# A change to a kernel

A Trainium2 kernel in raw Bass. Each change is traced through the code before it is run; then its result is given, and at the end why.

## The inputs

The reference program's inputs, by name, type and shape:

~~~text
x: float32 [3125, 128]
src: int32 [103125]
dst: int32 [103125]
L0_gnn_Wl1: float32 [128, 128]
L0_gnn_bl1: float32 [128]
L0_gnn_Wr1: float32 [128, 128]
L0_gnn_Wl2: float32 [128, 128]
L0_gnn_bl2: float32 [128]
L0_gnn_Wr2: float32 [128, 128]
L1_gnn_W_self: float32 [128, 128]
L1_gnn_b_self: float32 [128]
L1_gnn_W_neigh: float32 [128, 128]
L1_gnn_b_neigh: float32 [128]
L2_gnn_W_neigh1: float32 [128, 128]
L2_gnn_W_self1: float32 [128, 128]
L2_gnn_b_self1: float32 [128]
L2_gnn_W_neigh2: float32 [128, 128]
L2_gnn_W_self2: float32 [128, 128]
L2_gnn_b_self2: float32 [128]
L2_gnn_W_neigh3: float32 [128, 128]
L2_gnn_W_self3: float32 [128, 128]
L2_gnn_b_self3: float32 [128]
L3_gnn_Wq: float32 [128, 128]
L3_gnn_bq: float32 [128]
L3_gnn_Wk: float32 [128, 128]
L3_gnn_bk: float32 [128]
L3_gnn_Wv: float32 [128, 128]
L3_gnn_bv: float32 [128]
L3_gnn_Wo: float32 [128, 128]
L3_gnn_bo: float32 [128]
L3_gnn_gamma1: float32 [128]
L3_gnn_beta1: float32 [128]
L3_gnn_gamma2: float32 [128]
L3_gnn_beta2: float32 [128]
~~~

## The kernel

This version passes the check below. Parts that the changes do not touch are left out, as marked.

~~~python
from contextlib import ExitStack
import concourse.bass as bass
from concourse import mybir
F32 = mybir.dt.float32
BF16 = mybir.dt.bfloat16
I32 = mybir.dt.int32
ALU = mybir.AluOpType
ACT = mybir.ActivationFunctionType
AX = mybir.AxisListType
ENG = mybir.EngineType
P = 128
N = 3125
E = 103125
D = 128
# ... lines 15 to 41 left out
AHEAD = 4
# ... lines 43 to 51 left out
LAG = {0: (0, 1, 0, 2), 1: (0, 1, 0, 3), 2: (1, 2, 3, 3), 3: (1, 2, 0, 2), 4: (0, 0, 0, 1), 5: (0, 0, 0, 1), 6: (0, 1, 0, 1)}
# ... lines 53 to 70 left out
    def slot(self, n=2):
        return self.c % n
    def count(self, engine, sem, held=None):
# ... lines 74 to 77 left out
    def landed(self, engine, sems, held=None):
# ... lines 79 to 86 left out
        self.engine, self.sem, self.steps, self.turned = engine, sem, 0, 0
# ... lines 88 to 95 left out
    def step(self, ins):
        self.start(ins)
        self.settle()
# ... lines 99 to 108 left out
        before = chain.steps
# ... lines 110 to 118 left out
        before = chain.steps
# ... lines 120 to 183 left out
def phase(nc, stack, tag="", clear=False):
    handles = []
    def sb(name, shape, dt=F32):
        return stack.enter_context(nc.sbuf_tensor(name + tag, shape, dt))
    def ps(name, n):
        return [stack.enter_context(nc.psum_tensor(f"{name}{i}{tag}", [P, 512], F32)) for i in range(n)]
    def sem(name):
        if not clear:
            return stack.enter_context(nc.semaphore(name + tag))
# ... lines 193 to 199 left out
    return sb, ps, sem
def build_counts(nc, t, v, counts):
# ... lines 202 to 204 left out
    with ExitStack() as ctx:
        sb, ps, sem = phase(nc, ctx, "_build", clear=True)
# ... lines 207 to 223 left out
        share = ps("share", 2 * GB)
# ... lines 225 to 252 left out
        consts, start_ready, keys_ready = sem("consts"), sem("start_ready"), sem("keys_ready")
# ... lines 254 to 265 left out
        def _(sp):
# ... lines 267 to 289 left out
        def _(pool):
# ... lines 291 to 295 left out
            nc.gpsimd.memset(one[:, :], 1.0).then_inc(consts, 1)
# ... lines 297 to 314 left out
            def either_over():
                chain.step(nc.gpsimd.tensor_tensor(col_over, col_over, pair_over[:, :], ALU.add))
            def edges_over():
                chain.step(nc.gpsimd.tensor_tensor(col_over, col_over, is_edge, ALU.mult))
            def any_fails():
                pool.wait_ge(flat_tested, 1)
                nc.gpsimd.tensor_tensor(test[:, 0, :], test[:, 0, :], col_over, ALU.add).then_inc(all_tested, 1)
# ... lines 322 to 337 left out
        def _(dve):
# ... lines 339 to 361 left out
            dve.wait_ge(consts, 1)
# ... lines 363 to 370 left out
            chain.step(nc.vector.scalar_tensor_tensor(key[:, :], src_tile[:, :], float(WP), pair_rel[:, :], ALU.mult, ALU.add))
            chain.step(nc.vector.tensor_copy(low_b, low[:, :]))
            nc.vector.tensor_scalar(key_b, key[:, :], float(-MID), None, ALU.add).then_inc(keys_ready, 1)
# ... lines 374 to 396 left out
            def turn(k, last=False, flag=False):
                for j in range(UB // GB):
# ... lines 399 to 403 left out
                    _, first = nc.values_load_multi_w_load_instructions(
                        pair_starts[:, :, bass.ds(k * (UB // 2) + j * (GB // 2), GB // 2), 0], engines=(ENG.DVE,), min_val=0,
                        max_val=NA - WP, skip_runtime_bounds_check_because="bounded above by the min, below by the node numbers")
                    for i in range(GB):
# ... lines 408 to 411 left out
                        nc.vector.tensor_tensor(window, share[GB * j + i][:, 0:KW].rearrange("p (t w) -> p t w", w=WP), window,
                                                ALU.add).then_inc(column_sums, 1)
# ... lines 414 to 427 left out
        def _(act):
            act.wait_ge(zero_ready, 1)
            nc.scalar.activation(zeros_act, zero[:, :].to_broadcast([P, ends[3] - ends[2]]), ACT.Copy).then_inc(act_zeroed, 1)
            act.wait_ge(consts, 1)
# ... lines 432 to 449 left out
            def step(g):
                two_squares(g + 1)
                one_hot(g)
                other_squares(g + 1)
# ... lines 454 to 463 left out
        def _(pe):
# ... lines 465 to 485 left out
def dense_layers(nc, t, v, counts, by_edge=False):
    RING = 4
    with ExitStack() as ctx:
        sb, ps, sem = phase(nc, ctx, "_by_edge" if by_edge else "", clear=by_edge)
# ... lines 490 to 514 left out
        z_bank, t_bank, d_bank = ps("z_bank", AHEAD), ps("t_bank", 2), ps("d_bank", 2)
# ... lines 516 to 520 left out
        consts = sem("pass_consts")
# ... lines 522 to 617 left out
                def step(dt):
                    first = dt.k is None and dt.c == 0
                    if not (p == 0 and dt.k is None and dt.c < 2):
                        load_next(p, dt)
                    if p and first:
                        sp.wait_ge(d_done, NT * p)
                        sp.wait_ge(s_ready, NT * p)
                        if p < 6:
                            load_weights(p + 1)
                    stage(lambda d: store_x(p, d), dt, LAG[p][0] + 1)
                    stage(lambda d: store_h(p, d), dt, LAG[p][1] + 1)
                    stage(lambda d: store(p, d), dt, min(LAG[p][3] + 2, PEELED - 1))
                    stage(lambda d: store_queries(p, d), dt, PEELED - 1)
# ... lines 631 to 637 left out
        def pool_passes(pool, passes):
            chain = pool_chain
            if 0 in passes:
# ... lines 641 to 643 left out
                nc.gpsimd.memset(inv_root[:, :], -0.5).then_inc(consts, 1)
                pool.wait_ge(consts, 1)
# ... lines 646 to 659 left out
            def deviation(p, dt):
                n = nth(ALL, p, dt)
                if p in X_IN:
                    k = nth(X_IN, p, dt)
                    (k + 1).count(pool, var_ready, held)
                    chain.step(nc.gpsimd.tensor_scalar(col(n, VE), col(n, MV.start + 1), EPS_LN, None, ALU.add))
# ... lines 666 to 671 left out
            def self_term(p, dt):
# ... lines 673 to 677 left out
                nc.gpsimd.tensor_tensor(s_out[:, n.slot(), 0:D], ys[:, n.slot(), D:2 * D], bias[p % 2][:, 0:D],
                                        ALU.add).then_inc(s_ready, 1)
            for p in passes:
                if p:
                    weights_landed(pool, p)
                if p == 2:
                    nc.gpsimd.tensor_tensor(bias[0][:, 0:D], bias[0][:, 0:D], bias[0][:, D:2 * D], ALU.add).then_inc(bias_summed, 1)
                    pool.wait_ge(bias_summed, 1)
                def step(dt):
                    new_x, norm, _, last = LAG[p]
                    if p < 6:
                        stage(lambda d: self_term(p, d), dt, last + 1)
                    stage(lambda d: h_norm(p, d), dt, norm)
                    stage(lambda d: deviation(p, d), dt, new_x)
                    stage(lambda d: sum_norm(p, d), dt, 0)
                over_tiles(chain, step, LAG[p][3] + 1)
        def tensor_passes(pe, passes):
            chain = pe_chain
            pe.wait_ge(consts, 1)
            def transpose(p, dt):
# ... lines 698 to 700 left out
                nc.tensor.transpose(t_bank[n.slot()][:, 0:P], h[:, n.slot(), :], v.ident[:, :]).then_inc(t_done, 1)
# ... lines 702 to 730 left out
            begun_sources = [[0] * AHEAD for _ in range(PASSES + 1)]
# ... lines 732 to 787 left out
                def step(dt):
                    if p and (dt.k is not None or dt.c < NT):
                        neighbour_sum(p, dt)
                        return
                    filling = dt.k is None and NT <= dt.c and 0 < p < 6 and not by_edge
                    if filling and dt.c == NT:
                        begin(p + 1, FILL[p][0])
                    stage(lambda d: transpose(p, d), dt, TURNED[p])
                    if filling:
                        begin(p + 1, FILL[p][1])
                    stage(lambda d: products(p, d), dt, TURNED[p])
                    if filling:
                        begin(p + 1, FILL[p][2])
                    if p == 0 and not by_edge:
                        stage(source_for_first_tiles, dt, PEELED - 1)
# ... lines 803 to 805 left out
        def scalar_passes(act, passes):
            chain = act_chain
            act.wait_ge(consts, 1)
# ... lines 809 to 812 left out
            def turned(p, dt):
# ... lines 814 to 816 left out
                nc.scalar.activation(hT[:, n.slot(), :], t_bank[n.slot()][:, 0:P], ACT.Copy).then_inc(hT_ready, 1)
# ... lines 818 to 886 left out
                def step(dt):
                    new_x, norm, log, last = LAG[p]
                    if p in (0, 1, 6):
                        stage(lambda d: turned(p, d), dt, TURNED[p])
                    stage(lambda d: log_map(p, d), dt, log)
                    if norm:
                        stage(lambda d: next_h(p, d), dt, norm)
                    stage(lambda d: tanh(p, d), dt, new_x)
                    if p not in (0, 1, 6):
                        stage(lambda d: turned(p, d), dt, TURNED[p])
                    stage(lambda d: second(p, d), dt, last)
                    stage(lambda d: sum_squares(p, d), dt, 0)
                    stage(lambda d: logs(p, d), dt, norm)
                    if p == 6:
                        stage(lambda d: query_part(p, d), dt, last + 2)
                    if not norm:
                        stage(lambda d: next_h(p, d), dt, norm)
                over_tiles(chain, step, LAG[p][3] + 2 * (p == 6))
        def vector_passes(dve, passes):
# ... lines 906 to 908 left out
            def new_out(p, dt):
                n = nth(ALL, p, dt)
                this = out[:, n.slot(), :]
                if p:
# ... lines 913 to 920 left out
                    nc.vector.tensor_reduce(z_sum[:, :], z[:, 0:YW].rearrange("p (k d) -> p d k", k=PARTS), AX.X,
                                            ALU.add).then_inc(z_read, 1)
# ... lines 923 to 926 left out
                    nc.vector.scalar_tensor_tensor(this, z_sum[:, :], inv_now, s_in[:, k.slot(), :], ALU.mult,
                                                   ALU.add).then_inc(out_ready, 1)
            def new_x(p, dt):
# ... lines 930 to 935 left out
                if p:
# ... lines 937 to 947 left out
                    if p == 6:
                        nc.vector.tensor_tensor(x_now, this, x_now, ALU.add).then_inc(x_ready, 1)
                    else:
                        nc.vector.scalar_tensor_tensor(x_now, this, col(n, FAC), x_now, ALU.mult, ALU.add).then_inc(x_ready, 1)
# ... lines 952 to 990 left out
            def biased(p, dt):
# ... lines 992 to 996 left out
                chain.step(nc.vector.tensor_tensor(qkv[:, dt.slot(), 0:2 * D], d_bank[n.slot()][:, 0:2 * D], bias[p % 2][:, :], ALU.add))
                nc.vector.tensor_tensor(qkv[:, dt.slot(), 2 * D:3 * D], d_bank[n.slot()][:, 2 * D:3 * D], bq, ALU.add).then_inc(qkv_ready, 1)
# ... lines 999 to 1024 left out
                def step(dt):
                    if p == 0:
                        input_step(dt)
                        return
                    x, norm, log, last = LAG[p]
                    stage(lambda d: log_factor(p, d), dt, log)
                    if norm > x:
                        stage(lambda d: norm_bias(p, d), dt, norm)
                    if x:
                        stage(lambda d: new_x(p, d), dt, x)
                    stage(lambda d: new_out(p, d), dt, 0)
                    stage(lambda d: log_argument(p, d), dt, norm)
                    if not x:
                        stage(lambda d: new_x(p, d), dt, x)
                    stage(lambda d: second(p, d), dt, last + 1 + 2 * (p == 6))
                    if p == 6:
                        stage(lambda d: biased(p, d), dt, last + 1)
                over_tiles(chain, step, LAG[p][3] + 1 + 2 * (p == 6))
        def run(passes):
            with nc.Block() as block:
                block.sync(lambda sp: sync_passes(sp, passes))
                block.gpsimd(lambda pool: pool_passes(pool, passes))
                block.tensor(lambda pe: tensor_passes(pe, passes))
                block.scalar(lambda act: scalar_passes(act, passes))
                block.vector(lambda dve: vector_passes(dve, passes))
        if not by_edge:
            run(ALL)
            return
        for p in ALL:
            if p:
                sum_by_edge(nc, t, v, counts, z_bank[0], y3[(p - 1) % 2], f"_{p}")
            run((p,))
def attention(nc, t, v, counts):
    RG = GS
    LEAD_OF_GATHERS = 3
# ... lines 1060 to 1065 stand in the diff
    with ExitStack() as ctx:
        room = Room(counts)
        sb, ps, sem = phase(nc, ctx)
        rows_kv = room.take("rows_kv", [P, RG, GC, 2 * D])
        rel_wide = room.take("rel_wide", [P, 2, GE], BF16)
        node_of_edge = room.take("spread", [P, 2, GE], BF16)
        pick = room.take("pick", [P, MR, GC, P])
        msg = room.take("msg", [P, MR, GC, TW])
        prod = room.take("prod", [P, WIDE])
        queries = room.take("queries", [P, 2, QN, D], BF16)
        shift = room.take("shift", [P, 2, P])
        total = room.take("total", [P, 2, TW])
        h_in, x_in = room.take("h_in", [P, 2, D]), room.take("x_in", [P, 2, D])
        h1, h2 = room.take("h1", [P, D]), room.take("h2", [P, 2, D])
        n2, n2T = room.take("n2", [P, D]), room.take("n2T", [P, D])
        out_sum, res = room.take("out_sum", [P, D]), room.take("res", [P, 2, D])
        src_cols = sb("a_src", [P, NC], I32)
        rel_cols = sb("a_rel", [P, NC])
        index = sb("a_index", [P, RG, GC], I32)
        score, clipped = sb("a_score", [P, 2, GC * H]), sb("a_clipped", [P, 2, GC * H])
        first_wide = sb("a_first", [P, LEAD + NG + 4], I32)
# ... lines 1087 to 1092 stand in the diff
        eps, inv_root = sb("a_eps", [P, 1]), sb("a_inv_root", [P, 1])
        query_lane, over = sb("a_query_lane", [P, 1]), sb("a_over", [P, 1])
        apart, one = sb("a_apart", [P, 2, GC * P], BF16), sb("a_one", [P, 1])
        wo = sb("a_wo", [P, D])
        gamma1, beta1 = sb("a_gamma1", [P, D]), sb("a_beta1", [P, D])
        gamma2, beta2 = sb("a_gamma2", [P, 1]), sb("a_beta2", [P, 1])
        bo, ones_row = sb("a_bo", [1, D]), sb("a_ones", [1, P])
        q_bank, acc_bank = ps("aq_bank", QB), ps("acc_bank", 2)
        (t_bank,), (c_bank,) = ps("at_bank", 1), ps("ac_bank", 1)
        src_ld, cols_ld, w_ld = sem("a_src_ld"), sem("a_cols_ld"), sem("a_w_ld")
        wide_ld, q_ld, h_ld, x_ld = ([sem(f"{n}{i}") for i in range(2)] for n in ("a_wide_ld", "a_q_ld", "a_h_ld", "a_x_ld"))
        out_st = sem("a_out_st")
        gathered = [sem(f"a_gathered{i}") for i in range(RG)]
        consts, lane_ready = sem("a_consts"), sem("a_lane")
        index_ready, spread_ready, shift_ready = sem("a_index"), sem("a_spread"), sem("a_shift")
        q_done, prod_done, sum_done, clip_done, exp_done = (sem(f"a_{n}") for n in ("q_done", "prod", "sum", "clip", "exp"))
        pick_done, msg_done, agg_done, acc_done, total_ready = (sem(f"a_{n}") for n in ("pick", "msg", "agg", "acc", "total"))
        h1_ready, var1, rstd1, var2, rstd2 = (sem(f"a_{n}") for n in ("h1", "var1", "rstd1", "var2", "rstd2"))
        n2_ready, t_done, n2T_ready, c_done, res_ready = (sem(f"a_{n}") for n in ("n2", "t_done", "n2T", "c_done", "res"))
        dve_steps, act_steps, pool_steps = sem("a_dve"), sem("a_act"), sem("a_pool")
        held = sem("a_held")
        block = ctx.enter_context(nc.Block())
        def steps_from(i, k=None):
            return Num(i, k, PAIR), Num(i // GS, k, 2), i % GS
        def sub(s):
            return s.k is not None or 0 <= s.c < NS
        def group(g):
            return g.k is not None or 0 <= g.c < NG
        def by_power(g):
            return g.k is None and g.c >= NG - 2
        def over_steps(step, chain=None, per_turn=0):
            for i in range(PAIR):
                step(*steps_from(i))
            def turn(k):
                for i in range(PAIR):
                    step(*steps_from(PAIR + i, k))
            turns = NG // 2 - 2
            if chain is None:
                return turn, turns
# ... lines 1132 to 1136 left out
        def _(sp):
# ... lines 1138 to 1140 left out
            def bases(pair, k=None):
                at = pair * 2 if k is None else k * 2 + pair * 2
                _, regs = nc.values_load_multi_w_load_instructions(
# ... lines 1144 to 1146 left out
                _, query_regs = nc.values_load_multi_w_load_instructions(
# ... lines 1148 to 1189 left out
            _, first_bases = nc.values_load_multi_w_load_instructions(
                v.query_bases[0:1, 0:QN], engines=(ENG.SP,), min_val=0, max_val=QLAST,
                skip_runtime_bounds_check_because="bounded above by the min, below by the node numbers")
            load_queries(Num(0), first_bases)
            sp.dma_start(wo[:, :], t["L3_gnn_Wo"]).then_inc(w_ld, 16)
            sp.dma_start(bo[:, :], t["L3_gnn_bo"].rearrange("(a n) -> a n", a=1)).then_inc(w_ld, 16)
            sp.dma_start(gamma1[:, :], t["L3_gnn_gamma1"].partition_broadcast(P)).then_inc(w_ld, 16)
            sp.dma_start(beta1[:, :], t["L3_gnn_beta1"].partition_broadcast(P)).then_inc(w_ld, 16)
            sp.dma_start(gamma2[:, :], t["L3_gnn_gamma2"].rearrange("(p a) -> p a", a=1)).then_inc(w_ld, 16)
            sp.dma_start(beta2[:, :], t["L3_gnn_beta2"].rearrange("(p a) -> p a", a=1)).then_inc(w_ld, 16)
            for i in range(2):
                turn(Num(i), regs, i)
            with sp.Fori(0, NG // 2 - 2) as k:
                regs = bases(1, k)
                for i in range(2):
                    turn(Num(2 + i, k, 2), regs, i)
            for p in range(NG // 2 - 1, NG // 2 + 1):
                regs = bases(p)
                for i in range(2):
                    turn(Num(2 * p + i), regs, i)
            sp.wait_ge(out_st, NG * 16 + 16)
        @block.gpsimd
        def _(pool):
            nc.gpsimd.iota(iota[:, :].bitcast(I32), [[1, P]], base=0, channel_multiplier=0).then_inc(consts, 1)
            pool.wait_ge(consts, 1)
            nc.gpsimd.tensor_copy(iota[:, :], iota[:, :].bitcast(I32)).then_inc(consts, 1)
            nc.gpsimd.memset(total[:, 1, :], 0.0).then_inc(consts, 1)
            nc.gpsimd.memset(ones_row[:, :], 1.0).then_inc(consts, 1)
            nc.gpsimd.memset(eps[:, :], EPS_LN).then_inc(consts, 1)
# ... lines 1219 to 1224 stand in the diff
                    (s - (RG - 1)).count(pool, msg_done, held)
                    (s - (LEAD_OF_GATHERS - 1)).count(pool, prod_done, held)
                    preloaded = s.k is None and s.c < RG - 1
                    for c in range(GC):
                        column = v.first_index[:, s.c * GC + c:s.c * GC + c + 1] if preloaded else index[:, j, c:c + 1]
                        nc.gpsimd.indirect_dma_start(rows_kv[:, j, c, :], None, v.kv,
                                                     bass.IndirectOffsetOnAxis(column, 0)).then_inc(gathered[j], 16)
            turn, turns = over_steps(step)
            with pool.Fori(0, turns) as k:
                turn(k)
            tail(step)
            chain = Chain(pool, pool_steps)
            chain.step(nc.gpsimd.memset(inv_root[:, :], -0.5))
            for g in range(NG - 2, NG):
                for i, (var, ready) in enumerate(((var1, rstd1), (var2, rstd2))):
                    pool.wait_ge(var, g + 1)
                    chain.step(nc.gpsimd.tensor_scalar(stat[:, i, LOG:LOG + 1], stat[:, i, MV.start + 1:MV.stop], EPS_LN, None, ALU.add))
                    nc.gpsimd.tensor_tensor(stat[:, i, RSTD:RSTD + 1], stat[:, i, LOG:LOG + 1], inv_root[:, :],
                                            ALU.pow).then_inc(ready, 1)
        @block.scalar
        def _(act):
            chain = Chain(act, act_steps)
            act.wait_ge(src_ld, 16)
            def stage_index(s, j):
                nc.scalar.activation(index[:, j, :], src_cols[:, bass.ds(s.value(GC), GC)], ACT.Copy).then_inc(index_ready, 1)
            act.wait_ge(consts, 6)
            def square(s, g, j):
# ... lines 1252 to 1268 left out
            def step(s, g, j):
                if group(g + 1):
                    squared = square(s + GS, g + 1, j)
                if sub(s):
                    (s + 1).count(act, clip_done)
                    (s - (MR - 1)).count(act, agg_done)
                    nc.scalar.activation(msg[:, s.slot(MR), :, D:TW], clipped[:, s.slot(), :].rearrange("p (c h) -> p c h", c=GC),
                                         ACT.Exp).then_inc(exp_done, 1)
                if sub(s + (RG - 1)):
                    stage_index(s + (RG - 1), (j - 1) % RG)
                if group(g + 1):
                    one_hot(s + GS, g + 1, j, squared)
                g1, g2 = g - 1, g - 2
                ending = g.k is None and g.c == NG
                if j == (0 if ending else 2) and group(g1):
                    (g1 + 1).count(act, acc_done)
                    (g1 - 1).count(act, h1_ready)
                    nc.scalar.activation(total[:, g1.slot(), :], acc_bank[g1.slot()][:, 0:TW], ACT.Copy).then_inc(total_ready, 1)
                if j == 0 and group(g2):
                    (g2 + 1).count(act, t_done)
                    g2.count(act, c_done)
                    nc.scalar.activation(n2T[:, :], t_bank[:, 0:P], ACT.Identity, bias=beta2[:, :], scale=gamma2[:, :]).then_inc(n2T_ready, 1)
                if j == 3 and group(g1) and not by_power(g1):
                    rstd(g1, 0, var1, rstd1)
                if j == 4 and group(g1) and not by_power(g1):
                    rstd(g1, 1, var2, rstd2)
            over_steps(step, chain, 4 + PAIR)
# ... lines 1296 to 1302 stand in the diff
                    (s + 1).count(pe, spread_ready)
                    if j == 0:
                        pe.wait_ge(q_ld[g.slot()], (g.c // 2 + 1) * 16 * QN * PARTS if g.k is None else
                                   g.k * (16 * QN * PARTS) + (g.c // 2 + 1) * 16 * QN * PARTS)
                    (s - (QB - 1)).count(pe, prod_done)
                    for c in range(GC):
                        ins = nc.tensor.matmul(q_bank[s.slot(QB)][:, c * P:c * P + P],
                                               node_of_edge[0:PARTS * QW, g.slot(), (j * GC + c) * P:(j * GC + c) * P + P],
                                               queries[0:PARTS * QW, g.slot(), j * QN // GS, :], start=True, stop=True)
                    ins.then_inc(q_done, 1)
            def step(s, g, j):
                spread(s + QUERIES_AHEAD, g + (j + QUERIES_AHEAD) // GS, (j + QUERIES_AHEAD) % GS)
                s2 = s - 2
                if sub(s2):
                    ga = g if j >= 2 else g - 1
                    if j == 2:
                        (ga - 1).count(pe, total_ready)
                    (s2 + 1).count(pe, msg_done)
                    (s2 + 1).count(pe, pick_done)
                    (s2 + 1).count(pe, exp_done)
                    for c in range(GC):
                        ins = nc.tensor.matmul(acc_bank[ga.slot()][:, 0:TW], pick[:, s2.slot(MR), c, :], msg[:, s2.slot(MR), c, :],
                                               start=j == 2 and c == 0, stop=False)
                    ins.then_inc(agg_done, 1)
                g1, g2 = g - 1, g - 2
                ending = g.k is None and g.c == NG
                if j == (0 if ending else 1) and group(g1):
                    (g1 + 1).count(pe, shift_ready)
                    g1.count(pe, total_ready)
                    nc.tensor.matmul(acc_bank[g1.slot()][:, 0:TW], shift[:, g1.slot(), :], total[:, (g1 - 1).slot(), :],
                                     start=False, stop=True).then_inc(acc_done, 1)
                if j == 0 and group(g2):
                    (g2 + 1).count(pe, n2_ready)
                    g2.count(pe, n2T_ready)
                    nc.tensor.transpose(t_bank[:, 0:P], n2[:, :], v.ident[:, :]).then_inc(t_done, 1)
                if j == 1 and group(g2):
                    (g2 + 1).count(pe, n2T_ready)
# ... lines 1340 to 1345 stand in the diff
            with pe.Fori(0, turns) as k:
                turn(k)
            tail(step)
        @block.vector
        def _(dve):
            chain = Chain(dve, dve_steps)
            dve.wait_ge(cols_ld, 32)
            dve.wait_ge(consts, 8)
            chain.step(nc.vector.tensor_copy(query_lane[:, :], v.lane[:, :]))
            for n in range(1, PARTS):
                chain.step(nc.vector.tensor_scalar(over[:, :], v.lane[:, :], float(n * QW), float(-QW), ALU.is_ge, ALU.mult))
                chain.step(nc.vector.tensor_tensor(query_lane[:, :], query_lane[:, :], over[:, :], ALU.add))
            chain.settle()
            dve.sem_inc(lane_ready, 1)
            chain.step(nc.vector.tensor_scalar(based[:, :], first_wide[:, :], float(LASTBASE), None, ALU.min))
            chain.step(nc.vector.tensor_tensor(shift_col[:, :], based[:, LEAD - 1:LEAD - 1 + NG], based[:, LEAD:LEAD + NG], ALU.subtract))
            chain.step(nc.vector.tensor_scalar(shift_col[:, :], shift_col[:, :], v.lane[:, :], None, ALU.add))
            def shift_nodes(g):
                (g - 1).count(dve, acc_done)
                nc.vector.tensor_tensor(shift[:, g.slot(), :], iota[:, :],
                                        shift_col[:, bass.ds(g.value(), 1)].to_broadcast([P, P]), ALU.is_equal).then_inc(shift_ready, 1)
            def attended(g):
                tot = total[:, g.slot(), :]
                (g + 1).count(dve, total_ready)
                chain.step(nc.vector.tensor_tensor(den[:, 0, :], tot[:, D:TW], thousandth[:, :].to_broadcast([P, H]), ALU.add))
                chain.step(nc.vector.reciprocal(den[:, 1, :], den[:, 0, :]))
                chain.step(nc.vector.tensor_tensor(h1[:, :].rearrange("p (h d) -> p h d", h=H), tot[:, 0:D].rearrange("p (h d) -> p h d", h=H),
                                                   den[:, 1, :].unsqueeze(2).to_broadcast([P, H, DH]), ALU.mult))
                g.landed(dve, h_ld)
                nc.vector.tensor_tensor(h1[:, :], h1[:, :], h_in[:, g.slot(), :], ALU.add).then_inc(h1_ready, 1)
# ... lines 1376 to 1378 left out
                nc.vector.bn_aggr(stat[:, 0, MV], stat[:, 0, BN]).then_inc(var1, 1)
            def normed(y, x, i):
                return nc.vector.scalar_tensor_tensor(y, x, stat[:, i, MV.start:MV.start + 1],
                                                      stat[:, i, RSTD:RSTD + 1].to_broadcast([P, D]), ALU.subtract, ALU.mult)
            def refine(i):
                var, root = stat[:, i, MV.start + 1:MV.stop], stat[:, i, RSTD:RSTD + 1]
                step_ = stat[:, i, LOG:LOG + 1]
                chain.step(nc.vector.scalar_tensor_tensor(step_, var, EPS_LN, root, ALU.add, ALU.mult))
                chain.step(nc.vector.scalar_tensor_tensor(step_, step_, -0.5, root, ALU.mult, ALU.mult))
                chain.step(nc.vector.scalar_tensor_tensor(root, step_, 1.5, root, ALU.add, ALU.mult))
            def first_norm(g):
                h2_now = h2[:, g.slot(), :]
                (g + 1).count(dve, rstd1)
                if not by_power(g):
                    refine(0)
                chain.step(normed(h2_now, h1[:, :], 0))
                chain.step(nc.vector.tensor_tensor(h2_now, h2_now, gamma1[:, :], ALU.mult))
                chain.step(nc.vector.tensor_tensor(h2_now, h2_now, beta1[:, :], ALU.add))
                chain.step(nc.vector.bn_stats(stat[:, 1, BN], h2_now))
                dve.sem_inc(held, 1)
                nc.vector.bn_aggr(stat[:, 1, MV], stat[:, 1, BN]).then_inc(var2, 1)
            def second_norm(g):
                (g + 1).count(dve, rstd2)
                if not by_power(g):
                    refine(1)
                g.count(dve, t_done)
                normed(n2[:, :], h2[:, g.slot(), :], 1).then_inc(n2_ready, 1)
            def result(g):
                (g + 1).count(dve, c_done)
                chain.step(nc.vector.scalar_tensor_tensor(out_sum[:, :], c_bank[:, 0:D], 0.0, h2[:, g.slot(), :], ALU.max, ALU.add))
                g.landed(dve, x_ld)
                dve.wait_ge(out_st, (g + 1).value(16))
                nc.vector.tensor_tensor(res[:, g.slot(), :], out_sum[:, :], x_in[:, g.slot(), :], ALU.add).then_inc(res_ready, 1)
            dve.wait_ge(w_ld, 96)
            dve.wait_ge(consts, 5)
            def step(s, g, j):
                s1 = s - 1
                if sub(s):
                    turn = (s.c // RG + 1) * 16 * GC
                    dve.wait_ge(gathered[j], turn if s.k is None else s.k * (PAIR // RG * 16 * GC) + turn)
                    (s + 1).count(dve, q_done)
                    nc.vector.tensor_tensor(prod[:, :].rearrange("p (c d) -> p c d", c=GC), q_bank[s.slot(QB)][:, :].rearrange("p (c d) -> p c d", c=GC),
                                            rows_kv[:, j, :, 0:D], ALU.mult).then_inc(prod_done, 1)
                    (s - (MR - 1)).count(dve, agg_done)
                    nc.vector.tensor_tensor(pick[:, s.slot(MR), :, :], rel_cols[:, bass.ds(s.value(GC), GC)].unsqueeze(2).to_broadcast([P, GC, P]),
                                            iota[:, :].unsqueeze(1).to_broadcast([P, GC, P]), ALU.is_equal).then_inc(pick_done, 1)
                    (s + 1).count(dve, prod_done)
                    nc.vector.tensor_reduce(score[:, s.slot(), :], prod[:, :].rearrange("p (n d) -> p n d", d=DH), AX.X,
                                            ALU.add).then_inc(sum_done, 1)
                if sub(s1):
                    (s1 + 1).count(dve, exp_done)
                    wide = msg[:, s1.slot(MR), :, :]
                    nc.vector.tensor_tensor(wide[:, :, 0:D].rearrange("p c (h d) -> p c h d", h=H),
                                            rows_kv[:, (j - 1) % RG, :, D:2 * D].rearrange("p c (h d) -> p c h d", h=H),
                                            wide[:, :, D:TW].unsqueeze(3).to_broadcast([P, GC, H, DH]), ALU.mult).then_inc(msg_done, 1)
                if sub(s):
                    (s + 1).count(dve, sum_done)
                    nc.vector.scalar_tensor_tensor(clipped[:, s.slot(), :], score[:, s.slot(), :], -5.0,
                                                   five[:, :].to_broadcast([P, GC * H]), ALU.max, ALU.min).then_inc(clip_done, 1)
                g1, g2 = g - 1, g - 2
                if j == 0 and group(g):
                    shift_nodes(g)
                ending = g.k is None and g.c == NG
                if j == (0 if ending else 3) and group(g1):
                    attended(g1)
                if j == (1 if ending else 2) and group(g2):
                    result(g2)
                if j == (2 if ending else 4) and group(g1):
                    first_norm(g1)
                if j == (3 if ending else 5) and group(g1):
                    second_norm(g1)
            over_steps(step, chain, 2 * 15)
            tail(step)
def add_by_edge(nc, t, v, sb, stack, tag, bank, table=None):
    attend = table is None
    _, _, sem = phase(nc, stack, f"_ge{tag}", clear=True)
# ... lines 1455 to 1465 left out
    same, before = sb("same", [P, P], dt), sb("before", [P, P])
# ... lines 1467 to 1471 left out
    cols_in, consts, low_ready, zeroed, tables_ready, landed, row_in, staged = (sem(n) for n in ("cols_in", "consts", "low_ready", "zeroed", "tables_ready", "landed", "row_in", "staged"))
# ... lines 1473 to 1482 left out
    with nc.Block() as block:
        @block.sync
        def _(sp):
            sp.dma_start(src_cols[:, :], t["src_cols"]).then_inc(cols_in, 16)
            sp.dma_start(dst_cols[:, :], t["dst_cols"]).then_inc(cols_in, 16)
            sp.wait_ge(consts, 1)
# ... lines 1489 to 1500 left out
        def _(pool):
# ... lines 1502 to 1505 left out
            nc.gpsimd.affine_select(out=lower[:, :], in_=ones[:, :], compare_op=ALU.is_gt, fill=0.0, base=0,
                                    pattern=[[-1, P]], channel_multiplier=1).then_inc(consts, 1)
# ... lines 1508 to 1523 left out
        def _(act):
# ... lines 1525 to 1535 left out
        def _(pe):
# ... lines 1537 to 1545 left out
        def _(dve):
# ... lines 1547 to 1551 left out
            dve.wait_ge(consts, 1)
            def chunk(k):
# ... lines 1554 to 1559 left out
                chain.step(nc.vector.scalar_tensor_tensor(target[:, :], dup[:, :], float(2 * PAD_DST), dst_f[:, at], ALU.mult, ALU.add))
                if attend:
                    dve.wait_ge(got, k * (16 * GATHERS) + 16 * GATHERS)
                    chain.step(nc.vector.tensor_tensor(prod[:, :], rows_in[:, 0:D], q_rows[:, :], ALU.mult))
                    chain.step(nc.vector.tensor_reduce(score[:, :], prod[:, :].rearrange("p (h d) -> p h d", h=H), AX.X, ALU.add))
# ... lines 1565 to 1571 left out
                    nc.vector.tensor_tensor(new[:, :], bank[:, 0:TW], old[:, :], ALU.add).then_inc(new_ready, 1)
                else:
                    nc.vector.tensor_reduce(count[:, :], same[:, :], AX.X, ALU.add).then_inc(msg_ready, 1)
# ... lines 1575 to 1577 left out
                    chain.step(nc.vector.tensor_reduce(part_sum[:, :], bank[:, 0:YW].rearrange("p (k d) -> p d k", k=PARTS), AX.X, ALU.add))
                    chain.step(nc.vector.tensor_tensor(new[:, 0:D], part_sum[:, :], old[:, 0:D], ALU.add))
                    nc.vector.tensor_scalar(new[:, D:TW], old[:, D:TW], count[:, :], None, ALU.add).then_inc(new_ready, 1)
# ... lines 1581 to 1586 left out
def attention_by_edge(nc, t, v, work):
    with ExitStack() as ctx:
# ... lines 1589 to 1593 left out
        with ExitStack() as edge:
            sb, ps, sem = phase(nc, edge, clear=True)
            rows_, wide = sb("gs_rows", [P, TW]), sb("gs_wide", [P, D])
            bank, = ps("gs_bank", 1)
            ld, widened, done, copied, held = (sem(f"gs_{n}") for n in ("ld", "widened", "done", "copied", "held"))
            with nc.Block() as block:
                @block.sync
                def _(sp):
# ... lines 1602 to 1607 left out
                def _(dve):
# ... lines 1609 to 1613 left out
                def _(pe):
# ... lines 1615 to 1619 left out
                def _(act):
# ... lines 1621 to 1625 left out
def finish(nc, t, v, sums, tag=""):
    with ExitStack() as ctx:
        sb, ps, sem = phase(nc, ctx, tag)
        RING = 4
# ... lines 1630 to 1632 left out
        wo = sb("wo", [P, D])
        vectors = {n: sb(f"f_{n}", [P, D]) for n in ("bo", "gamma1", "beta1", "gamma2", "beta2")}
# ... lines 1635 to 1639 left out
        h2 = sb("f_h2", [P, RING, D])
        n2 = sb("f_n2", [P, RING, D])
        n2T = sb("f_n2T", [P, 2, D])
        prod, total = sb("f_prod", [P, 2, D]), sb("f_total", [P, 2, D])
        ones_row = sb("f_ones", [1, P])
# ... lines 1645 to 1647 left out
        a_bank, b_bank, c_bank = ps("fa_bank", 2), ps("fb_bank", 2), ps("fc_bank", 2)
        w_in, consts = sem("f_w_in"), sem("f_consts")
        h_ld, x_ld, st = sems("f_h_ld"), sems("f_x_ld"), sems("f_st")
        attn_ready, a_done, a_read, norm2_ready, n2_ready, b_done, n2T_ready, c_done, prod_ready, total_ready, res_ready = (
            sem(f"f_{n}") for n in ("attn_ready", "a_done", "a_read", "norm2_ready", "n2_ready",
                                    "b_done", "n2T_ready", "c_done", "prod_ready", "total_ready", "res_ready"))
# ... lines 1654 to 1658 left out
        def _(sp):
            sp.dma_start(wo[:, :], t["L3_gnn_Wo"]).then_inc(w_in, 16)
# ... lines 1661 to 1671 left out
            def step(dt):
                stage(load_h, dt, 0)
                stage(load_x, dt, 1)
                stage(store, dt, LAST)
# ... lines 1676 to 1680 left out
        def _(pool):
            chain = Chain(pool, pool_steps)
            chain.step(nc.gpsimd.memset(ones_row[:, :], 1.0))
            nc.gpsimd.memset(inv_root[:, :], -0.5).then_inc(consts, 1)
            pool.wait_ge(consts, 1)
            pool.wait_ge(w_in, 16 * 6)
            def deviation(i):
                def one(dt):
                    s = stat[:, i, dt.slot(RING), :]
                    (dt + 1).count(pool, var_ready[i], held)
                    chain.step(nc.gpsimd.tensor_scalar(s[:, VE:VE + 1], s[:, MV.start + 1:MV.stop], EPS_LN, None, ALU.add))
                    nc.gpsimd.tensor_tensor(s[:, RSTD:RSTD + 1], s[:, VE:VE + 1], inv_root[:, :], ALU.pow).then_inc(rstd_ready[i], 1)
                return one
            def scale(dt):
# ... lines 1695 to 1697 left out
                nc.gpsimd.tensor_tensor(n2_now, n2_now, vectors["beta2"][:, :], ALU.add).then_inc(n2_ready, 1)
            def result(dt):
# ... lines 1700 to 1702 left out
                nc.gpsimd.tensor_tensor(res[:, dt.slot(RING), :], total[:, dt.slot(), :], x_in[:, dt.slot(RING), :],
                                        ALU.add).then_inc(res_ready, 1)
            def step(dt):
                stage(deviation(0), dt, FIRST)
                stage(scale, dt, SECOND + 1)
                stage(result, dt, LAST)
                stage(deviation(1), dt, SECOND)
            over_tiles(chain, step, LAST)
        @block.tensor
        def _(pe):
            pe.wait_ge(w_in, 16 * 6)
            pe.wait_ge(consts, 1)
# ... lines 1715 to 1722 left out
            def product(dt):
                (dt + 1).count(pe, n2T_ready)
                (dt - 1).count(pe, prod_ready)
                nc.tensor.matmul(c_bank[dt.slot()][:, 0:D], n2T[:, dt.slot(), :], wo[:, :], start=True, stop=False)
                nc.tensor.matmul(c_bank[dt.slot()][:, 0:D], ones_row[:, :], vectors["bo"][0:1, :], start=False,
                                 stop=True).then_inc(c_done, 1)
            def step(dt):
                stage(transpose_values, dt, 0)
                stage(transpose_normed, dt, SECOND + 1)
                stage(product, dt, SECOND + 1)
            over_tiles(Chain(pe, sp_steps), step, LAST)
        @block.scalar
        def _(act):
            def copy(dt):
                (dt + 1).count(act, b_done)
                (dt - 1).count(act, c_done)
                nc.scalar.activation(n2T[:, dt.slot(), :], b_bank[dt.slot()][:, 0:P], ACT.Copy).then_inc(n2T_ready, 1)
            def relu(dt):
                (dt + 1).count(act, c_done)
                (dt - 1).count(act, total_ready)
                nc.scalar.activation(prod[:, dt.slot(), :], c_bank[dt.slot()][:, 0:D], ACT.Relu).then_inc(prod_ready, 1)
            def step(dt):
                stage(relu, dt, LAST)
                stage(copy, dt, SECOND + 1)
            over_tiles(Chain(act, act_steps), step, LAST)
        @block.vector
        def _(dve):
            chain = Chain(dve, dve_steps)
            dve.wait_ge(w_in, 16 * 6)
            def step(dt):
# ... lines 1753 to 1755 left out
                h1_now, h2_now = h1[:, first.slot(RING), :], h2[:, second.slot(RING), :]
# ... lines 1757 to 1762 left out
                if on[1]:
                    (first + 1).count(dve, a_done)
                    first.landed(dve, h_ld)
                    nc.vector.tensor_tensor(h1_now, a_bank[first.slot()][:, 0:P], h_in[:, first.slot(RING), :],
                                            ALU.add).then_inc(a_read, 1)
                if on[0]:
                    at = bass.ds(values.value(P), P)
                    den_step = chain.start(nc.vector.tensor_scalar(den[:, :], sums[:, 1, at], 0.001, None, ALU.add))
# ... lines 1771 to 1784 left out
                if on[2]:
                    chain.wait(gamma_step)
                    beta_step = chain.start(nc.vector.tensor_tensor(h2_now, h2_now, vectors["beta1"][:, :], ALU.add))
# ... lines 1788 to 1791 left out
                if on[3]:
                    (third - (RING - 1)).count(dve, b_done)
                    normed(h2[:, third.slot(RING), :], third, 1, n2[:, third.slot(RING), :]).then_inc(norm2_ready, 1)
# ... lines 1795 to 1797 left out
                if on[4]:
                    (last + 1).count(dve, prod_ready)
                    (last - 1).count(dve, res_ready)
                    nc.vector.tensor_tensor(total[:, last.slot(), :], prod[:, last.slot(), :], h2[:, last.slot(RING), :],
                                            ALU.add).then_inc(total_ready, 1)
# ... lines 1803 to 1842 left out
~~~

## The check

Each version is built for the chip and then run in the instruction-level simulator with its race detector on. The run must end, and the outputs must be finite and agree with the reference within bounds. A version can fail by a data race, a semaphore race, a deadlock, NaN or inf, wrong values, a read of memory that it has not written, or a refusal by the build. The simulator fills memory that was never written with NaN and refuses most reads of bytes that still belong to an earlier tile.

## Change 1, to the kernel above

~~~diff
--- before.py
+++ after.py
@@ -1060,6 +1060,7 @@
     QUERIES_AHEAD = 2
     QB = 4
     MR = 6
+    IDLE_PRODUCTS = 8
     PAIR = 2 * GS
     WIDE = GC * P
     BN, MV, LOG, RSTD = slice(0, 6), slice(6, 8), 8, 9
@@ -1087,6 +1088,7 @@
         based = sb("a_based", [P, LEAD + NG + 4])
         shift_col = sb("a_shift_col", [P, NG])
         den = sb("a_den", [P, 2, H])
+        still = sb("a_still", [P, 4 * P], BF16)
         five, thousandth = sb("a_five", [P, 1]), sb("a_thousandth", [P, 1])
         stat = sb("a_stat", [P, 2, 12])
         iota = sb("a_iota", [P, P])
@@ -1219,6 +1221,7 @@
             nc.gpsimd.memset(one[:, :], 1.0).then_inc(consts, 1)
             nc.gpsimd.memset(five[:, :], 5.0).then_inc(consts, 1)
             nc.gpsimd.memset(thousandth[:, :], 0.001).then_inc(consts, 1)
+            nc.gpsimd.memset(still[:, :], 0.0).then_inc(consts, 1)
             def step(s, g, j):
                 if sub(s):
                     (s - (RG - 2)).count(pool, index_ready, held)
@@ -1296,7 +1299,7 @@
             tail(step)
         @block.tensor
         def _(pe):
-            pe.wait_ge(consts, 5)
+            pe.wait_ge(consts, 9)
             pe.wait_ge(w_ld, 96)
             def spread(s, g, j):
                 if sub(s):
@@ -1340,6 +1343,8 @@
                     g2.count(pe, res_ready)
                     nc.tensor.matmul(c_bank[:, 0:D], n2T[:, :], wo[:, :], start=True, stop=False)
                     nc.tensor.matmul(c_bank[:, 0:D], ones_row[:, :], bo[:, :], start=False, stop=True).then_inc(c_done, 1)
+                for _ in range(IDLE_PRODUCTS):
+                    nc.tensor.matmul(t_bank[:, P:4 * P], still[:, 0:P], still[:, P:4 * P], start=True, stop=True)
             for i in range(QUERIES_AHEAD):
                 spread(Num(i), Num(0), i)
             turn, turns = over_steps(step)
~~~

### Trace

1. The hunks in order:
   - `IDLE_PRODUCTS = 8` is a Python constant.
   - `still` is an SBUF tile `[P, 4 * P]` in BF16, 512 × 2 = 1024 bytes per partition.
   - Pool gains `memset(still, 0.0)`, which increments `consts`.
   - The PE wait on `consts` goes from 5 to 9.
   - Each PE `step` ends with eight matmuls into `t_bank[:, P:4 * P]`, reading `still`, with no wait and no increment.

2. Does `consts` reach 9, and who fills `still`? The Pool increments in order are iota 1, the tensor_copy 2, total 3, ones_row 4, eps 5, one 6, five 7, thousandth 8 and still 9. The memset covers all 512 columns. No PE wait precedes this one, and `pe.wait_ge(consts, 9)` needs all nine increments, so the tile is written before the first matmul. Act's wait for 6 and DVE's waits for 8 and 5 precede the ninth increment in count, and the new memset follows every one they counted. No cycle arises, because the printed Pool lines up to it wait only on `consts` itself.

3. Are the operands legal? The stationary operand is `still[:, 0:P]`, 128 × 128 bf16, and the moving operand is 128 × 384 bf16. The output is 128 × 384 fp32, columns 128 to 511, which is bytes 512 to 2047 of one 2 KiB bank. Moving width 384 stays within 512. The eight PSUM banks here are q_bank 4, acc_bank 2, t_bank 1 and c_bank 1, so none is added. The SBUF growth is 1 KiB; the total depends on `Room` and lines left out, so it cannot be formed.

4. Can the zeros spoil values? `start=True` clears written-bits over the whole of `t_bank`, including columns 0 to 127. The Trainium skill's PSUM page says that clearing touches bits and leaves data alone. The transpose into `t_bank[:, 0:P]` is one finished write on which nothing accumulates. The open group in `acc_bank` and the pair in `c_bank` lie in other banks. Every product is 0, so no NaN comes from here, and columns 128 to 511 have no printed reader.

5. Who else touches this bank, and when? Act reads it at `j == 0`: `(g2 + 1).count(act, t_done)`, then `activation(n2T, t_bank[:, 0:P], ...)` with `.then_inc(n2T_ready, 1)`. PE writes it by the transpose at `j == 0`, guarded by `g2.count(pe, n2T_ready)`, and now by the idle matmuls of every step.

6. First trips by hand. For g = 0 and 1, `group(g2)` is false, so Act does not read `t_bank`, and the matmuls run alone. At g = 2, j = 0, g2 = 0: PE waits `n2_ready` >= 1, transposes and raises `t_done` to 1. The next printed instructions on PE are the eight matmuls, with no wait between. Act, on `t_done` >= 1 and `c_done` >= 0, starts its read of the same bank on all 128 partitions.

7. Does anything order that read with the eight matmuls? The first PE wait on the read's increment is at j = 1: `(g2 + 1).count(pe, n2T_ready)`, value 1. It precedes the idle products of j = 1 and later steps, so those are closed. The eight of j = 0 come before it in PE's queue. On Act's side, `t_done` marks the transpose, not the products after it. The read and the j = 0 products are therefore unordered both ways.

8. A middle and a last trip. At a general g in the loop, j = 0 transposes group g − 2 after n2T_ready >= g − 2, so the earlier read is over; the new read again meets the eight products that follow. In the tail, the j = 0 branch holds while `group(g2)` is true, with the same shape. It repeats once for each group.

9. Do disjoint columns excuse it? Act reads bytes 0 to 511, PE writes bytes 512 to 2047, so no byte is shared. The Trainium skill's PSUM page states that a TensorE write and a ScalarE read of one bank and quadrant at the same time collide, disjoint columns included, and that guarding goes by bank. Before the change each `t_bank` transpose waited on the previous read and each read waited on `t_done`, so the bank was always handed over; the new products take it without a handover.

10. Weighing: `consts`, operand shapes and values all close. The remaining fault is the unordered access to `t_bank`, present from g = 2 and likely to overlap in time, since eight 384-column products follow the transpose directly. The forecast is a PSUM bank conflict between PE and Act. The doubt is whether the detector judges by bytes alone.

Verdict before the run: it fails with a data race (chance of passing: 20 in 100).

### Result

The version failed with a data race.

~~~text
PsumBankConflict: PSUM bank conflict (core 0): Activation READ(at_bank0) and the earlier PE WRITE(at_bank0) both use PSUM bank 6, partitions 0-31, and nothing orders them: the earlier instruction is PE instruction #5152 and engine Activation is only synchronized with PE instructions through #5144.
Prior Instruction I-15146 :  PE Matmult out=[dt.float32@at_bank0_set+128:[[512, 128], [1, 384]]] in=[dt.bfloat16@a_still_set+128:[[512, 128], [1, 384]], dt.bfloat16@a_still_set:[[512, 128], [1, 128]]] start_tensor_calc=True stop_tensor_calc=True tile_size=(128, 128) tile_position=(0, 0) 
Current Instruction I-14517 : ACT Activation wait:S[a_t_done]>=R[Activation_tmp_14514] out=[dt.float32@counts_set+21072:[[39264, 128], [1, 128]]] in=[dt.float32@at_bank0_set:[[512, 128], [1, 128]], dt.float32@a_beta2_set:[[1, 128], [1, 1]], dt.float32@a_gamma2_set:[[1, 128], [1, 1]], 0] func=ActivationFunctionType.Identity  update:S[a_n2T]++1
~~~

## Trying a fix

Steps 6 and 7 found it: PE #5144 is likely the `t_done` transpose, #5152 the eighth idle product behind it, and Activation's `n2T` read of `at_bank0`, bank 6, waits only through #5144. The products must precede that transpose at `j == 0`, yet follow the `n2T_ready` wait at `j == 1`.

~~~diff
--- before.py
+++ after.py
@@ -1335,8 +1335,4 @@
                     nc.tensor.matmul(acc_bank[g1.slot()][:, 0:TW], shift[:, g1.slot(), :], total[:, (g1 - 1).slot(), :],
                                      start=False, stop=True).then_inc(acc_done, 1)
-                if j == 0 and group(g2):
-                    (g2 + 1).count(pe, n2_ready)
-                    g2.count(pe, n2T_ready)
-                    nc.tensor.transpose(t_bank[:, 0:P], n2[:, :], v.ident[:, :]).then_inc(t_done, 1)
                 if j == 1 and group(g2):
                     (g2 + 1).count(pe, n2T_ready)
@@ -1346,4 +1342,8 @@
                 for _ in range(IDLE_PRODUCTS):
                     nc.tensor.matmul(t_bank[:, P:4 * P], still[:, 0:P], still[:, P:4 * P], start=True, stop=True)
+                if j == 0 and group(g2):
+                    (g2 + 1).count(pe, n2_ready)
+                    g2.count(pe, n2T_ready)
+                    nc.tensor.transpose(t_bank[:, 0:P], n2[:, :], v.ident[:, :]).then_inc(t_done, 1)
             for i in range(QUERIES_AHEAD):
                 spread(Num(i), Num(0), i)
~~~

At `j == 0` the transpose now closes the step, so `t_done` also covers its eight products. The previous read was awaited at `j == 1` of the preceding group, and the next products follow the new wait there. The two moved branches exclude each other by `j`, so no wait is added and no cycle arises. The tail and the detector's handling of the loop's edge are not printed, which leaves a small doubt. Chance of passing: 90 in 100.

The patched version passed the check.

The run confirms that the reordered step passes. It does not show how a chip behaves, as the patched version was not run on one. The patch cures the fault: all eight products per step stay and no wait is added. Each `j == 0` transpose now queues behind its products, so they can no longer overlap Activation's read. The patch moves one branch only, the `j == 0` transpose, not two as the text before the run says; the `j == 1` branch stays where it was. A `(g2 + 1).count(pe, n2T_ready)` between the transpose and the products, with the old order kept, would be another repair, untested.

## Why change 1 failed

The rule, from the message and the Trainium skill's PSUM page, is that two engines' accesses are guarded by bank and 32-partition quadrant, disjoint columns included. Before the change `t_done` and `n2T_ready` handed the bank over in both directions.

A run on a chip would be harmed where the two accesses overlap in time: the page reports error 1004 and mostly wrong data for a ScalarE read overlapping a TensorE write. This kernel on a chip: not run.

The trace in hindsight. The forecast before the first run was right, and steps 6 and 7 decided it. Recounted: nine `consts` increments, 1024 bytes of `still`, output bytes 512 to 2047, banks 4 + 2 + 1 + 1 = 8. The result settles the doubt of step 10: the detector judges by bank, since columns 0 to 127 and the columns from 128 share no byte. Step 8's tail rests partly on `tail`, whose definition is left out. Step 3 left the SBUF total open; the message shows that the build got through. The patched version passed, which bears the forecast of the repair out.

To carry over. When filler matmuls are added to a PSUM bank that another engine reads or writes, check that each one is ordered with that access wherever both touch the same 32-partition quadrant of the bank, whatever the columns. A semaphore raised by an earlier matmul does not cover matmuls queued after it.
